# A change to a kernel

A Trainium2 kernel in raw Bass. Each change is traced through the code before it is run; then its result is given, and at the end why.

## The inputs

From the reference program:

~~~python
kernel_name = 'mk_adaln_d1_jaxref_r4_3e8f2e'
~~~

The reference program's inputs, by name, type and shape:

~~~text
L0_attn_x: float32 [4, 512, 512]
L0_attn_Wxproj: float32 [257, 512]
L0_attn_Winproj: float32 [128, 512]
L0_attn_Woutproj: float32 [512, 128]
L0_attn_conv_w: float32 [512, 1, 4]
L0_attn_conv_b: float32 [512]
L0_attn_A_log: float32 [128]
L0_attn_D: float32 [512]
L0_ffn_w_router: float32 [2, 512]
L0_ffn_w_fc: float32 [2, 2048, 512]
L0_ffn_w_proj: float32 [2, 512, 2048]
L0_c: float32 [4, 512]
L0_wmod: float32 [512, 3072]
~~~

## The kernel

This version passes the check below. Parts that the changes do not touch are left out, as marked.

~~~python
import concourse.bass as bass
from concourse import mybir
import numpy as np
from contextlib import ExitStack
F32 = mybir.dt.float32
F32R = mybir.dt.float32r
I32 = mybir.dt.int32
U32 = mybir.dt.uint32
ALU = mybir.AluOpType
ACT = mybir.ActivationFunctionType
P = 128
NB = 4
L = 512
DM = 512
S = 128
TAPS = 4
PAD = TAPS - 1
HID = 2048
NE = 2
TOK = NB * L
KT = DM // P
TJ = L // P
TILE = 256
SUB = TILE // P
NT = TOK // TILE + 1
ROWS = NT * TILE
HB = 256
# ... lines 28 to 34 stand in the diff
    def __init__(self, eng, sem):
        self.eng, self.sem, self.n = eng, sem, 0
    def mark(self, ins):
        ins.then_inc(self.sem, 1)
        self.n += 1
        return self.n
    def settle(self):
        self.eng.wait_ge(self.sem, self.n)
    def link(self, ins):
        self.mark(ins)
        self.settle()
def wait(eng, sem, count):
    if isinstance(count, int) and count <= 0:
        return
    eng.wait_ge(sem, count)
def build(nc, x, cT, wmod, wx, win, wout, conv_w, conv_b, A_log, Dvec, w_router, wffn, out):
    with ExitStack() as ctx:
        base = (nc.sbuf_base + 63) // 64 * 64
        def at(name, shape, dt, offset):
            return nc.alloc_sbuf_tensor_at(name, shape, dt, offset=base + offset)
        def sem(name):
            return ctx.enter_context(nc.semaphore(name))
        def psum(name):
# ... lines 58 to 64 stand in the diff
        AB = HM * TILE * 4
        o_a = o_acc + NT * SUB * DM * 4
        o_const = o_a + 5 * AB
        raw = at("raw", [P, CH, 512], F32, o_raw)
        Whi = at("Whi", [P, 2, CH, 512], F32R, o_whi)
# ... lines 70 to 72 left out
        acc = at("acc", [P, NT * SUB, DM], F32, o_acc)
        sorted_rows = at("sorted_rows", [P, NT * SUB, DM], F32, o_acc)
        alo = at("alo", [P, HM, TILE], F32R, o_a)
        ahi = at("ahi", [P, HM, TILE], F32R, o_a + AB)
# ... lines 77 to 85 stand in the diff
        def take(name, shape, dt=F32):
            o = cur[0]
            cur[0] += (int(np.prod(shape[1:])) * 4 + 31) // 32 * 32
# ... lines 89 to 95 stand in the diff
        lw = take("lw", [P, L])
        delta = take("delta", [P, L])
        dA = take("dA", [P, L])
        o_wr = cur[0]
        Bu = take("Bu", [P, L])
        hs = take("hs", [P, L])
        hT = take("hT", [P, KT, L + PAD])
        o_xc = cur[0]
# ... lines 104 to 126 stand in the diff
            o = cur[0]
            cur[0] += (int(np.prod(shape[1:])) * 4 + 31) // 32 * 32
            assert cur[0] <= top, cur[0] - top
            return at(name, shape, dt, o)
        ident = const("ident", [P, P])
# ... lines 132 to 138 stand in the diff
        cw = const("cw", [P, KT, TAPS])
        cb = const("cb", [P, KT])
        Dv = const("Dv", [P, KT])
# ... lines 142 to 149 stand in the diff
        ve = const("ve", [P, TJ])
        r0 = const("r0", [P, TJ])
# ... lines 152 to 155 left out
        st2 = const("st2", [P, TJ, 6])
        mv2 = const("mv2", [P, TJ, 2])
        ve2 = const("ve2", [P, TJ])
        r02 = const("r02", [P, TJ])
        lnv2 = const("lnv2", [P, TJ])
        tt2 = const("tt2", [P, TJ])
# ... lines 162 to 194 stand in the diff
        s_wm = [sem(f"wmod_landed{i}") for i in range(6)]
        s_small = sem("small_landed")
        s_wt = sem("mixer_weights_landed")
        s_wr = sem("router_landed")
        s_gbc = sem("ga_broadcast_landed")
        s_bc = sem("mod_broadcast_landed")
        s_md = sem("mod_stored")
        s_x = [sem(f"x_landed{b}") for b in range(NB)]
        s_raw = [sem("raw_fc_landed"), sem("raw_proj_landed")]
        s_xs = [sem(f"sorted_landed{i}") for i in range(NT)]
# ... lines 205 to 210 stand in the diff
        s_dconst = sem("dve_consts")
        s_sil = sem("silu_exp_done")
        s_silu = sem("silu_ready")
        s_mc = sem("mod_columns_done")
        s_cols = sem("mod_columns_ready")
# ... lines 216 to 225 stand in the diff
        s_l0 = sem("mixer_ln_step")
        s_r0 = sem("mixer_rstd_guess")
# ... lines 228 to 245 left out
        s_x2 = sem("x2_ready")
        s_ve2 = sem("expert_stats_ready")
# ... lines 248 to 251 left out
        s_lg = sem("margin_products_ready")
        s_h2m = sem("h2_scaled")
        s_h2 = sem("h2_ready_pool")
        s_h2d = sem("h2_ready_dve")
# ... lines 256 to 262 stand in the diff
        s_pos = sem("positions_ready")
        s_tid = sem("token_numbers_ready")
# ... lines 265 to 277 left out
        s_yy = [sem(f"y_done{s}") for s in range(SUB)]
        s_au = [sem("a_used0"), s_yy[SUB - 1]]
        s_yu = [sem(f"y_used{s}") for s in range(SUB)]
        s_fin = sem("final_steps")
        s_or = [sem(f"out_row_ready{s}") for s in range(SUB)]
        EARLY = {0: (0, 1, 2), 1: (3, 4, 5), 2: (6, 7)}
        DVE_H2 = (2, 3)
# ... lines 285 to 288 left out
        def _(sp):
            def load_wmod(n, row):
                sp.dma_start(wm[n][:, :, :], wmod[row]).then_inc(s_wm[n], 16)
            sp.dma_start(c_sb[:, :], cT).then_inc(s_c, 16)
            sp.dma_start(x_in[:, 0], x[0]).then_inc(s_x[0], 16)
            load_wmod(0, 1)
            load_wmod(1, 0)
            for dst, src in ((cw[:, :, :], conv_w), (cb[:, :], conv_b), (Dv[:, :], Dvec), (Al[:, :], A_log)):
                sp.dma_start(dst, src).then_inc(s_small, 16)
# ... lines 298 to 320 stand in the diff
                sp.wait_ge(s_x2, TJ * (b - 1))
                sp.dma_start(x_in[:, b % 2], x[b]).then_inc(s_x[b], 16)
            for i in range(2):
                sp.wait_ge(s_whi, 4 * i + 4)
                sp.wait_ge(s_wlo, 4 * i + 4)
                sp.dma_start(raw[:, 4 * i:4 * i + 4], wffn[1, :, 4 * i:4 * i + 4]).then_inc(s_raw[i], 16)
            sp.wait_ge(s_sc1, 16 * (NB * TJ + SUB))
            sp.wait_ge(s_x2, TJ * NB)
            for t in range(NT):
                sp.dma_start(sorted_rows[:, SUB * t:SUB * t + SUB],
                             rows_dram[TILE * t:TILE * t + TILE].rearrange("(s p) d -> p s d", p=P)).then_inc(s_xs[t], 16)
            with sp.Fori(2, NHB) as hb:
                for i in range(2):
                    sp.wait_ge(s_whi, CH * (hb - 1) + 4 * i + 4)
                    sp.wait_ge(s_wlo, CH * (hb - 1) + 4 * i + 4)
                    sp.dma_start(raw[:, 4 * i:4 * i + 4], wffn[hb, :, 4 * i:4 * i + 4]).then_inc(s_raw[i], 16)
# ... lines 337 to 393 stand in the diff
                    pool.wait_ge(s_n0, 2)
# ... lines 395 to 405 stand in the diff
                pool.indirect_dma_start(out=res_dram, out_offset=bass.IndirectOffsetOnAxis(ap=gapI[:, g:g + 1], axis=0),
                                        in_=gap[:, :], in_offset=None).then_inc(s_sc2, 16)
            pool.wait_ge(s_sc1, 16 * (NB * TJ + SUB))
# ... lines 409 to 421 stand in the diff
        def _(act):
            def guess1(b):
# ... lines 424 to 427 left out
            def normalize1(b):
                act.wait_ge(s_rs, b + 1)
                wait(act, s_zT, KT * b)
                for j in range(TJ):
                    act.activation(z[:, j, :], x_in[:, b % 2, j, :], ACT.Identity, bias=nm[:, j:j + 1],
                                   scale=rs[:, j:j + 1]).then_inc(s_z, 1)
            def modulate1(b):
                wait(act, s_cv, KT * b)
                wait(act, s_pb, 2 * b)
                for k in range(KT):
                    act.wait_ge(s_zT, KT * b + k + 1)
                    act.activation(hT[:, k, PAD:PAD + L], pT[k % 2][:, :], ACT.Identity,
                                   bias=cols[:, 0, k, b:b + 1], scale=cols[:, 1, k, b:b + 1]).then_inc(s_hT, 1)
# ... lines 441 to 458 left out
            def guess2(b):
                act.wait_ge(s_ve2, b + 1)
                act.activation(lnv2[:, :], ve2[:, :], ACT.Ln).then_inc(s_l2, 1)
                act.wait_ge(s_l2, b + 1)
                act.activation(r02[:, :], lnv2[:, :], ACT.Exp, scale=-0.5).then_inc(s_r2, 1)
            def normalize2(b):
# ... lines 465 to 480 stand in the diff
            act.wait_ge(s_c, 16)
            act.activation(sc[:, :], c_sb[:, :], ACT.Exp, scale=-1.0).then_inc(s_sil, 1)
            guess1(0)
# ... lines 484 to 490 stand in the diff
            log_part(0)
            act.wait_ge(s_An, 1)
# ... lines 493 to 499 stand in the diff
                    exp_minus_abs(b + 1)
                    log_part(b + 1)
# ... lines 502 to 507 left out
                if b + 2 < NB:
                    guess1(b + 2)
# ... lines 510 to 518 stand in the diff
            def high_rows(t):
                for s in range(SUB * t, SUB * t + SUB):
# ... lines 521 to 523 left out
            def job(hb, t):
                i = NT * hb + t
                for m in range(HM):
                    act.wait_ge(s_h[m], i + 1)
                    wait(act, s_q[m], i)
                    act.activation(relu_h[:, m, :], hP[m][:, 0:TILE], ACT.Relu).then_inc(s_relu[m], 1)
                for m in range(HM):
                    act.wait_ge(s_q[m], i + 1)
                    wait(act, s_au[m], i)
                    act.activation(ahi[:, m, :], twice_h[:, m, :], ACT.Square, scale=0.5).then_inc(s_ah[m], 1)
                    wait(act, s_al2[m], i)
                    act.activation(a_full[:, m, :], twice_h[:, m, :], ACT.Square, scale=0.5).then_inc(s_af[m], 1)
            high_rows(0)
# ... lines 537 to 545 stand in the diff
            with act.Fori(1, NHB - 1) as hb:
                job(hb, 0)
                act.wait_ge(s_yy[SUB - 1], NT * hb)
                for i in range(2):
                    with act.Fori(4 * i, 4 * i + 4) as c:
                        job(hb, c + 1)
                        act.wait_ge(s_raw[i], 16 * (hb + 2))
                        split(hb + 1, c)
            with act.Fori(0, NT) as t:
# ... lines 555 to 578 stand in the diff
                    for j in range(TJ):
                        if k == 0:
                            pe.wait_ge(s_z, TJ * b + j + 1)
                        mm = pe.transpose(pT[k % 2][:, P * j:P * j + P], z[:, j, P * k:P * k + P], ident[:, :])
                    mm.then_inc(s_zT, 1)
            def products(b):
                wait(pe, s_dl, b)
                for k in range(KT):
                    pe.wait_ge(s_hT, KT * b + k + 1)
                    mm = pe.matmul(pD[:, :], wdb[:, k, :], hT[:, k, PAD:PAD + L], start=(k == 0), stop=(k == KT - 1))
                mm.then_inc(s_pd, 1)
                wait(pe, s_hm, b)
                for n, bk in enumerate((pB, pC)):
                    for k in range(KT):
                        mm = pe.matmul(bk[:, :], wx_sb[:, k, S * n:S * n + S], hT[:, k, PAD:PAD + L],
# ... lines 594 to 600 left out
            def mixer_output(b):
# ... lines 602 to 604 left out
                for j in range(TJ):
# ... lines 606 to 611 left out
                    for m in range(KT):
                        mm = pe.matmul(pR[j % 2][:, P * m:P * m + P], xc[:, b % 2, m, tokens], diag[:, b, m, :],
                                       start=False, stop=(m == KT - 1))
                    mm.then_inc(s_y, 1)
            def prefix(b):
                pe.wait_ge(s_m1, b + 1)
                pe.wait_ge(s_x2, TJ * (b + 1))
# ... lines 619 to 637 stand in the diff
                mixer_output(b)
# ... lines 639 to 642 left out
            def transpose_rows(t):
                for s in range(SUB * t, SUB * t + SUB):
# ... lines 645 to 647 left out
                    for k in range(KT):
                        mm = pe.transpose(xP[s % 2][:, P * k:P * k + P], sorted_rows[:, s, P * k:P * k + P], ident[:, :])
                    mm.then_inc(s_xt, 1)
            PARTS = ((0, 0), (0, 1), (1, 0))
            W, XS, A = (Whi, Wlo), (XShi, XSlo), (ahi, alo)
# ... lines 653 to 730 left out
        def _(dve):
            own = Steps(dve, s_dve)
            def stats(rows, stt, mvt, vet, done):
                for j in range(TJ):
                    own.mark(dve.bn_stats(stt[:, j, :], rows(j)))
                own.settle()
                dve.sem_inc(s_pass, 1)
                for j in range(TJ):
                    own.mark(dve.bn_aggr(mvt[:, j, :], stt[:, j, :]))
                own.settle()
                dve.tensor_scalar(vet[:, :], mvt[:, :, 1], EPS, None, ALU.add).then_inc(done, 1)
# ... lines 742 to 756 left out
            def conv(b, tap, ks, done):
                for k in ks:
                    if tap == 0:
                        dve.wait_ge(s_y0, KT * b + k + 1)
                    else:
                        dve.wait_ge(s_dve, done[k])
                    ins = dve.scalar_tensor_tensor(xc[:, b % 2, k, :], hT[:, k, tap:tap + L],
                                                   cw[:, k, tap:tap + 1], xc[:, b % 2, k, :], ALU.mult, ALU.add)
                    if tap < PAD - 1:
                        done[k] = own.mark(ins)
                    else:
                        ins.then_inc(s_cv, 1)
# ... lines 769 to 774 left out
            def softplus(b):
                dve.wait_ge(s_lw, b + 1)
                own.link(dve.tensor_tensor(lw[:, :], lw[:, :], u[:, :], ALU.subtract))
                wait(dve, s_dA, b)
                dve.scalar_tensor_tensor(delta[:, :], pD[:, :], 0.0, lw[:, :], ALU.max, ALU.add).then_inc(s_dl, 1)
            def scan(b):
# ... lines 781 to 787 left out
                wait(dve, s_y, TJ * b)
                own.link(dve.tensor_tensor_scan(hs[:, :], dA[:, :], Bu[:, :], 0.0, ALU.mult, ALU.add))
                dve.wait_ge(s_pb, 2 * b + 2)
# ... lines 791 to 819 stand in the diff
                dve.wait_ge(s_m1, b + 1)
                own.link(dve.tensor_tensor(pos[:, :], m1[:, :], back[:, TJ * b:TJ * b + TJ], ALU.mult))
                own.link(dve.tensor_tensor(pos[:, :], pos[:, :], tokF[:, TJ * b:TJ * b + TJ], ALU.add))
# ... lines 823 to 826 left out
                dve.tensor_tensor(rank[:, :], rank[:, :], pR[0][:, 0:TJ], ALU.add).then_inc(s_rk, 1)
                dve.wait_ge(s_rk, b + 1)
                wait(dve, s_sc1, 16 * TJ * b)
                wait(dve, s_sc2, 16 * TJ * b)
# ... lines 831 to 859 stand in the diff
            dve.wait_ge(s_sil, 1)
# ... lines 861 to 870 stand in the diff
                if k < KT - 1:
# ... lines 872 to 902 stand in the diff
                wait(dve, s_sc2, 16 * TJ * b)
                taps = {}
# ... lines 905 to 914 left out
                if nxt:
                    conv(b + 1, 1, (2, 3), taps)
                    conv(b + 1, 2, range(KT), taps)
                stats2(b)
                if nxt:
# ... lines 920 to 944 stand in the diff
                    dve.wait_ge(s_xhi, s + 1)
                    dve.tensor_tensor(XSlo[:, :, P * s:P * s + P], xP[s % 2][:, :].rearrange("p (k t) -> p k t", k=KT),
                                      XShi[:, :, P * s:P * s + P].bitcast(F32), ALU.subtract).then_inc(s_xlo, 1)
            def twice(hb, t):
                i = NT * hb + t
                for m in range(HM):
                    dve.wait_ge(s_relu[m], i + 1)
                    wait(dve, s_af[m], i)
                    dve.tensor_tensor(twice_h[:, m, :], relu_h[:, m, :], hP[m][:, 0:TILE], ALU.add).then_inc(s_q[m], 1)
            def low(hb, t):
                i = NT * hb + t
                for m in range(HM):
                    dve.wait_ge(s_af[m], i + 1)
                    wait(dve, s_au[m], i)
                    dve.tensor_tensor(alo[:, m, :], a_full[:, m, :], ahi[:, m, :].bitcast(F32),
                                      ALU.subtract).then_inc(s_al2[m], 1)
            def accumulate(mode, hb, t):
                i = NT * hb + t
                for s in range(SUB):
                    dve.wait_ge(s_yy[s], i + 1)
                    sub = acc[:, bass.ds(SUB * t + s, 1), :].rearrange("p o d -> p (o d)")
                    if mode == "first":
                        dve.tensor_copy(sub, yP[s][:, :]).then_inc(s_yu[s], 1)
                    elif mode == "add":
                        dve.tensor_tensor(sub, sub, yP[s][:, :], ALU.add).then_inc(s_yu[s], 1)
                    else:
# ... lines 971 to 986 stand in the diff
                    low_rows(t + 1)
# ... lines 988 to 995 stand in the diff
                with dve.Fori(1, NT) as t:
                    twice(hb, t)
# ... lines 998 to 1007 stand in the diff
            accumulate("last", NHB - 1, NT - 1)
def kernel(**inputs):
# ... lines 1010 to 1012 left out
    def rows(m):
# ... lines 1014 to 1037 left out
~~~

## The check

Each version is built for the chip and then run in the instruction-level simulator with its race detector on. The run must end, and the outputs must be finite and agree with the reference within bounds. A version can fail by a data race, a semaphore race, a deadlock, NaN or inf, wrong values, a read of memory that it has not written, or a refusal by the build. The simulator fills memory that was never written with NaN and refuses most reads of bytes that still belong to an earlier tile.

## Change 1, to the kernel above

~~~diff
--- before.py
+++ after.py
@@ -28,7 +28,8 @@
 NHB = HID // HB
 HM = HB // P
 CH = 8
-ROW = 2 * DM + 8
+ROW = DM + 8
+MODW = 3 * DM + 8
 EPS = 1e-5
 NO_TOKEN = 2 * TOK - 1
 class Steps:
@@ -58,7 +59,7 @@
             return ctx.enter_context(nc.psum_tensor(name, [P, 512], F32))
         CHB = CH * 512 * 4
         o_raw, o_whi = 0, CHB
-        o_wlo = o_whi + CHB + TJ * ROW * 4
+        o_wlo = o_whi + CHB + 2 * TJ * ROW * 4
         o_xs = o_wlo + 2 * CHB
         XSB = KT * ROWS * 4
         o_acc = o_xs + 2 * XSB
@@ -77,9 +78,9 @@
         relu_h = at("relu_h", [P, HM, TILE], F32, o_a + 2 * AB)
         twice_h = at("twice_h", [P, HM, TILE], F32, o_a + 3 * AB)
         a_full = at("a_full", [P, HM, TILE], F32, o_a + 4 * AB)
-        res_row = [at(f"res_row{s}", [P, ROW], F32, o_raw + s * ROW * 4) for s in range(SUB)]
-        out_row = [at(f"out_row{s}", [P, DM], F32, o_raw + SUB * ROW * 4 + s * DM * 4) for s in range(SUB)]
-        res = at("res", [P, TJ, ROW], F32, o_whi + CHB)
+        res_row = [[at(f"res_row{o}_{s}", [P, ROW], F32, o_raw + (SUB * o + s) * ROW * 4) for s in range(SUB)] for o in range(2)]
+        gb_row = [[at(f"gb_row{o}_{s}", [P, DM], F32, o_whi + (SUB * o + s) * DM * 4) for s in range(SUB)] for o in range(2)]
+        res = at("res", [P, 2, TJ, ROW], F32, o_whi + CHB)
         z = at("z", [P, TJ, DM], F32, o_wlo + CHB)
         h2 = at("h2", [P, TJ, DM], F32, o_wlo + CHB + TJ * DM * 4)
         cur = [o_xs]
@@ -89,7 +90,7 @@
             assert cur[0] <= o_const, cur[0] - o_const
             return at(name, shape, dt, o)
         o_bc = cur[0]
-        bc = take("bc", [P, NB, 3, DM])
+        bc = take("bc", [P, NB, MODW])
         x_in = take("x_in", [P, 2, TJ, DM])
         u = take("u", [P, L])
         w1 = take("w1", [P, L])
@@ -104,23 +105,19 @@
         xc = take("xc", [P, 2, KT, L])
         diag = take("diag", [P, NB, KT, P])
         woutg = take("woutg", [P, NB, DM])
-        margin_w = take("margin_w", [P, NB, DM])
         wx_sb = take("wx_sb", [P, KT, 2 * S + 1])
         wdb = take("wdb", [P, KT, P])
         win_sb = take("win_sb", [P, KT, S])
         wout_sb = take("wout_sb", [P, DM])
-        gap = at("gap", [P, ROW], F32, o_a)
-        assert cur[0] <= o_a + 5 * AB
-        gap_over = cur[0] > o_a
-        if gap_over:
-            gap = take("gap2", [P, ROW])
+        junk = take("junk", [P, DM])
         slots = [o_bc, o_bc + KT * 2048, o_bc + 2 * KT * 2048, o_whi + CHB, o_whi + CHB + KT * 2048, o_xc + KT * 2048]
         wm = [at(f"wm{n}", [P, KT, 512], F32, o) for n, o in enumerate(slots)]
         wr = at("wr", [P, NE, DM], F32, o_wr)
         ga_bc = at("ga_bc", [P, NB, DM], F32, o_wlo + CHB + TJ * DM * 4)
+        row_sg = at("row_sg", [NB, DM], F32, o_wr - 3 * L * 4)
+        row_ab = at("row_ab", [NB, DM], F32, o_wr - 2 * L * 4)
         modrow = at("modrow", [NB, 4, DM], F32, o_raw)
-        row_sg = at("row_sg", [NB, DM], F32, o_raw + 4 * DM * 4)
-        row_ab = at("row_ab", [NB, DM], F32, o_raw + 5 * DM * 4)
+        packed = at("packed", [NB, MODW], F32, o_raw + 4 * DM * 4)
         cur = [o_const]
         top = 229368 - base
         def const(name, shape, dt=F32):
@@ -132,7 +129,7 @@
         before = const("before", [P, P])
         ones = const("ones", [P, P])
         wdiff = const("wdiff", [P, DM])
-        junk = const("junk", [P, DM])
+        gap = const("gap", [P, ROW])
         c_sb = const("c_sb", [P, KT * NB])
         sc = const("sc", [P, KT * NB])
         sct = const("sct", [P, KT * NB])
@@ -142,8 +139,6 @@
         Al = const("Al", [P, 1])
         Acol = const("Acol", [P, 1])
         cols = const("cols", [P, 3, KT, NB])
-        csg = const("csg", [P, KT * NB])
-        cab = const("cab", [P, KT * NB])
         Dga = const("Dga", [P, KT, NB])
         st = const("st", [P, TJ, 6])
         mv = const("mv", [P, TJ, 2])
@@ -162,33 +157,32 @@
         rs2 = const("rs2", [P, TJ])
         nm2 = const("nm2", [P, TJ])
         lg = const("lg", [P, TJ])
-        shift = const("shift", [P, NB])
         m1 = const("m1", [P, TJ])
         al = const("al", [P, TJ])
         eal = const("eal", [P, TJ])
-        topw = const("topw", [P, TJ])
+        den = const("den", [P, TJ])
         incl = const("incl", [P, TJ])
         rank = const("rank", [P, TJ])
         pos = const("pos", [P, TJ])
         run = const("run", [P, 1])
         posI = const("posI", [P, TJ], I32)
-        tokI = const("tokI", [P, NB * TJ], I32)
+        tokbat = const("tokbat", [P, NB * TJ, 2], I32)
         tokF = const("tokF", [P, NB * TJ])
         back = const("back", [P, NB * TJ])
         n0f = const("n0f", [P, 1])
         n0I = const("n0I", [P, 1], I32)
         gapf = const("gapf", [P, SUB])
         gapI = const("gapI", [P, SUB], I32)
-        idx_out = const("idx_out", [P, SUB], I32)
         bank = [psum(f"bank{i}") for i in range(8)]
         pT = bank[0:2]
         pB, pC, pD, pX = bank[2:6]
         pR = bank[6:8]
-        col_bank = [pX, pR[0], pR[1]]
         hP = bank[0:2]
         yP = bank[2:4]
         xP = bank[4:6]
-        mod_dram = nc.dram_tensor("mod_rows", [NB, 4 * DM], F32, kind="Internal").ap()
+        ga_dram = nc.dram_tensor("ga_rows", [NB, DM], F32, kind="Internal").ap()
+        gb_dram = nc.dram_tensor("gb_rows", [NB, DM], F32, kind="Internal").ap()
+        mod_dram = nc.dram_tensor("mod_rows", [NB, MODW], F32, kind="Internal").ap()
         rows_dram = nc.dram_tensor("sorted_tokens", [ROWS, DM], F32, kind="Internal").ap()
         res_dram = nc.dram_tensor("sorted_residuals", [ROWS, ROW], F32, kind="Internal").ap()
         s_c = sem("c_landed")
@@ -205,6 +199,7 @@
         s_rr = [sem(f"res_row_landed{i}") for i in range(SUB)]
         s_sc1 = sem("tokens_scattered")
         s_sc2 = sem("residuals_scattered")
+        s_gr = [sem(f"gb_row_landed{i}") for i in range(SUB)]
         s_out = [sem(f"out_scattered{i}") for i in range(SUB)]
         s_pass = sem("waits_passed")
         s_const = sem("pool_consts")
@@ -216,10 +211,10 @@
         s_mm = sem("mod_row_done")
         s_mr = sem("mod_row_ready")
         s_wdb = sem("delta_weights_ready")
+        s_Dga = sem("D_ga_ready")
         s_diag = sem("diagonals_ready")
         s_wd = sem("router_difference_ready")
         s_wg = sem("out_weights_ready")
-        s_mw = sem("margin_weights_ready")
         s_A = sem("A_exp_done")
         s_An = sem("A_ready")
         s_zz = sem("mixer_stats_ready")
@@ -256,7 +251,7 @@
         s_al = sem("margin_ready")
         s_ea = sem("margin_exp_ready")
         s_tw = sem("top_weight_ready")
-        s_gb = sem("gates_ready")
+        s_pad = sem("residual_padding_ready")
         s_m1 = sem("expert_mask_ready")
         s_pf = sem("prefix_counts_done")
         s_rk = sem("ranks_ready")
@@ -298,23 +293,23 @@
             for dst, src in ((wx_sb[:, :, :], wx), (win_sb[:, :, :], win), (wout_sb[:, :], wout)):
                 sp.dma_start(dst, src).then_inc(s_wt, 16)
             load_wmod(2, 2)
-            sp.dma_start(x_in[:, 1], x[1]).then_inc(s_x[1], 16)
             sp.dma_start(wr[:, :, :].rearrange("p e d -> p (e d)"),
                          w_router.rearrange("e d -> (e d)").partition_broadcast(P)).then_inc(s_wr, 16)
             load_wmod(3, 4)
+            sp.dma_start(x_in[:, 1], x[1]).then_inc(s_x[1], 16)
             load_wmod(4, 3)
             load_wmod(5, 5)
-            sp.wait_ge(s_mr, 1)
-            sp.dma_start(mod_dram[:, 0:DM], modrow[:, 0, :]).then_inc(s_md, 16)
+            sp.wait_ge(s_mr, 3)
+            sp.dma_start(ga_dram, modrow[:, 2, :]).then_inc(s_md, 16)
             sp.wait_ge(s_md, 16)
             for b in range(NB):
-                sp.dma_start(ga_bc[:, b, :], mod_dram[b, 0:DM].partition_broadcast(P)).then_inc(s_gbc, 16)
-            sp.wait_ge(s_mr, 4)
-            sp.dma_start(mod_dram[:, DM:4 * DM], modrow[:, 1:4, :].rearrange("b c d -> b (c d)")).then_inc(s_md, 16)
-            sp.wait_ge(s_md, 32)
+                sp.dma_start(ga_bc[:, b, :], ga_dram[b].partition_broadcast(P)).then_inc(s_gbc, 16)
+            sp.wait_ge(s_mr, 6)
+            sp.dma_start(mod_dram, packed[:, :]).then_inc(s_md, 16)
+            sp.dma_start(gb_dram, modrow[:, 3, :]).then_inc(s_md, 16)
+            sp.wait_ge(s_md, 48)
             for b in range(NB):
-                sp.dma_start(bc[:, b, :, :].rearrange("p c d -> p (c d)"),
-                             mod_dram[b, DM:4 * DM].partition_broadcast(P)).then_inc(s_bc, 16)
+                sp.dma_start(bc[:, b, :], mod_dram[b].partition_broadcast(P)).then_inc(s_bc, 16)
             for i in range(2):
                 sp.dma_start(raw[:, 4 * i:4 * i + 4], wffn[0][:, 4 * i:4 * i + 4]).then_inc(s_raw[i], 16)
             for b in range(2, NB):
@@ -337,57 +332,50 @@
             sp.wait_ge(s_whi, CH * NHB)
             sp.wait_ge(s_wlo, CH * NHB)
             sp.wait_ge(s_sc2, 16 * (NB * TJ + SUB))
-            def load_residual(t, s):
-                sp.dma_start(res_row[s][:, :], res_dram[bass.ds(TILE * t + P * s, P), :]).then_inc(s_rr[s], 16)
-            for s in range(SUB):
-                load_residual(0, s)
-            with sp.Fori(1, NT) as t:
+            for t in range(NT):
                 for s in range(SUB):
-                    sp.wait_ge(s_or[s], t)
-                    load_residual(t, s)
+                    wait(sp, s_out[s], 16 * (t - 1))
+                    sp.dma_start(res_row[t % 2][s][:, :], res_dram[TILE * t + P * s:TILE * t + P * s + P, :]).then_inc(s_rr[s], 16)
         @block.gpsimd
         def _(pool):
             pool.memset(ident[:, :], 0.0).then_inc(s_const, 1)
             pool.memset(before[:, :], 1.0).then_inc(s_const, 1)
-            pool.iota(tokI[:, :], pattern=[[P, NB * TJ]], base=0, channel_multiplier=1).then_inc(s_const, 1)
+            pool.iota(tokbat[:, :, 0], pattern=[[P, NB * TJ]], base=0, channel_multiplier=1).then_inc(s_const, 1)
+            pool.iota(tokbat[:, :, 1], pattern=[[1, NB], [0, TJ]], base=0, channel_multiplier=0).then_inc(s_const, 1)
             pool.memset(gap[:, :], 0.0).then_inc(s_const, 1)
-            pool.wait_ge(s_const, 4)
+            pool.wait_ge(s_const, 5)
             pool.affine_select(out=ident[:, :], in_=ident[:, :], compare_op=ALU.not_equal, fill=1.0, base=0,
                                pattern=[[-1, P]], channel_multiplier=1).then_inc(s_const, 1)
             pool.affine_select(out=before[:, :], in_=before[:, :], compare_op=ALU.is_gt, fill=0.0, base=0,
                                pattern=[[1, P]], channel_multiplier=-1).then_inc(s_const, 1)
-            pool.iota(gap[:, 2 * DM:2 * DM + 1].bitcast(I32), pattern=[[0, 1]], base=NO_TOKEN,
+            pool.iota(gap[:, DM + 1:DM + 2].bitcast(I32), pattern=[[0, 1]], base=NO_TOKEN,
                       channel_multiplier=0).then_inc(s_const, 1)
-            pool.wait_ge(s_const, 7)
+            pool.wait_ge(s_const, 8)
             pool.wait_ge(s_wt, 48)
             pool.wait_ge(s_gbc, 16 * NB)
             for b in range(NB):
                 pool.tensor_tensor(woutg[:, b, :], wout_sb[:, :], ga_bc[:, b, :], ALU.mult).then_inc(s_wg, 1)
-            pool.wait_ge(s_mr, 4)
-            pool.memset(res[:, :, 2 * DM:ROW], 0.0).then_inc(s_const, 1)
-            pool.wait_ge(s_const, 8)
-            pool.wait_ge(s_wd, 1)
+            pool.wait_ge(s_mr, 6)
+            pool.memset(res[:, :, :, DM:ROW], 0.0).then_inc(s_pad, 1)
+            pool.wait_ge(s_pad, 1)
             pool.wait_ge(s_bc, 16 * NB)
-            for b in range(NB):
-                pool.tensor_tensor(margin_w[:, b, :], bc[:, b, 0, :], wdiff[:, :], ALU.mult).then_inc(s_mw, 1)
             def low(hb, c):
                 pool.wait_ge(s_whi, CH * hb + c + 1)
                 pool.tensor_tensor(Wlo[:, hb % 2, c, :], raw[:, c, :], Whi[:, hb % 2, c, :].bitcast(F32),
                                    ALU.subtract).then_inc(s_wlo, 1)
             for b in range(NB):
-                wait(pool, s_sc2, 16 * TJ * b)
-                pool.tensor_copy(res[:, :, 2 * DM:2 * DM + 1].bitcast(I32),
-                                 tokI[:, TJ * b:TJ * b + TJ].rearrange("p (j o) -> p j o", o=1)).then_inc(s_tid, 1)
+                wait(pool, s_sc2, 16 * TJ * (b - 1))
+                pool.tensor_copy(res[:, b % 2, :, DM + 1:DM + 3].bitcast(I32), tokbat[:, TJ * b:TJ * b + TJ, :]).then_inc(s_tid, 1)
                 for n, j in enumerate(h2_by_pool(b)):
                     pool.wait_ge(s_lg, TJ * b + j + 1)
-                    pool.tensor_tensor(h2[:, j, :], h2[:, j, :], bc[:, b, 0, :], ALU.mult).then_inc(s_h2m, 1)
+                    pool.tensor_tensor(h2[:, j, :], h2[:, j, :], bc[:, b, 0:DM], ALU.mult).then_inc(s_h2m, 1)
                     pool.wait_ge(s_h2m, TJ * b + n + 1)
-                    pool.tensor_tensor(h2[:, j, :], h2[:, j, :], bc[:, b, 1, :], ALU.add).then_inc(s_h2, 1)
+                    pool.tensor_tensor(h2[:, j, :], h2[:, j, :], bc[:, b, DM:2 * DM], ALU.add).then_inc(s_h2, 1)
                 pool.wait_ge(s_pos, b + 1)
                 pool.wait_ge(s_h2, TJ * b + len(h2_by_pool(b)))
-                if b == NB - 1:
-                    pool.wait_ge(s_h2d, len(DVE_H2))
                 for j in range(TJ):
+                    if b == NB - 1 and j in DVE_H2:
+                        pool.wait_ge(s_h2d, DVE_H2.index(j) + 1)
                     pool.indirect_dma_start(out=rows_dram, out_offset=bass.IndirectOffsetOnAxis(ap=posI[:, j:j + 1], axis=0),
                                             in_=h2[:, j, :], in_offset=None).then_inc(s_sc1, 16)
                 if b == NB - 1:
@@ -395,11 +383,11 @@
                     for g in range(SUB):
                         pool.indirect_dma_start(out=rows_dram, out_offset=bass.IndirectOffsetOnAxis(ap=gapI[:, g:g + 1], axis=0),
                                                 in_=gap[:, 0:DM], in_offset=None).then_inc(s_sc1, 16)
-                pool.wait_ge(s_gb, TJ * (b + 1))
+                pool.wait_ge(s_tw, b + 1)
                 pool.wait_ge(s_tid, b + 1)
                 for j in range(TJ):
                     pool.indirect_dma_start(out=res_dram, out_offset=bass.IndirectOffsetOnAxis(ap=posI[:, j:j + 1], axis=0),
-                                            in_=res[:, j, :], in_offset=None).then_inc(s_sc2, 16)
+                                            in_=res[:, b % 2, j, :], in_offset=None).then_inc(s_sc2, 16)
                 for c in EARLY.get(b, ()):
                     low(0, c)
             for g in range(SUB):
@@ -409,13 +397,25 @@
             with pool.Fori(1, NHB) as hb:
                 with pool.Fori(0, CH) as c:
                     low(hb, c)
-            with pool.Fori(0, NT) as t:
+            def gather_gb(t):
+                for s in range(SUB):
+                    pool.wait_ge(s_rr[s], 16 * (t + 1))
+                    wait(pool, s_or[s], t - 1)
+                    pool.indirect_dma_start(out=gb_row[t % 2][s][:, :], out_offset=None, in_=gb_dram,
+                                            in_offset=bass.IndirectOffsetOnAxis(
+                                                ap=res_row[t % 2][s][:, DM + 2:DM + 3].bitcast(I32), axis=0)).then_inc(s_gr[s], 16)
+            pool.wait_ge(s_yy[SUB - 1], NT * (NHB - 1))
+            gather_gb(0)
+            gather_gb(1)
+            for t in range(NT):
                 for s in range(SUB):
                     pool.wait_ge(s_or[s], t + 1)
-                    pool.sem_inc(s_pass, 1)
-                    pool.indirect_dma_start(out=out, out_offset=bass.IndirectOffsetOnAxis(ap=idx_out[:, s:s + 1], axis=0),
-                                            in_=out_row[s][:, :], in_offset=None, bounds_check=TOK - 1,
+                    pool.indirect_dma_start(out=out, out_offset=bass.IndirectOffsetOnAxis(
+                                                ap=res_row[t % 2][s][:, DM + 1:DM + 2].bitcast(I32), axis=0),
+                                            in_=acc[:, SUB * t + s, :], in_offset=None, bounds_check=TOK - 1,
                                             oob_is_err=False).then_inc(s_out[s], 16)
+                if t + 2 < NT:
+                    gather_gb(t + 2)
             for s in range(SUB):
                 pool.wait_ge(s_out[s], 16 * NT)
         @block.scalar
@@ -465,16 +465,14 @@
                 act.wait_ge(s_rs2, b + 1)
                 wait(act, s_sc1, 16 * TJ * b)
                 for j in range(TJ):
-                    act.activation(h2[:, j, :], res[:, j, 0:DM], ACT.Identity, bias=nm2[:, j:j + 1],
+                    act.activation(h2[:, j, :], res[:, b % 2, j, 0:DM], ACT.Identity, bias=nm2[:, j:j + 1],
                                    scale=rs2[:, j:j + 1]).then_inc(s_z2, 1)
             def margin_exp(b):
                 act.wait_ge(s_al, b + 1)
                 act.activation(eal[:, :], al[:, :], ACT.Exp, scale=-1.0).then_inc(s_ea, 1)
-            def gates(b):
-                act.wait_ge(s_tw, b + 1)
-                for j in range(TJ):
-                    act.activation(res[:, j, DM:2 * DM], bc[:, b, 2, :], ACT.Identity,
-                                   scale=topw[:, j:j + 1]).then_inc(s_gb, 1)
+            def diagonals(b):
+                for k in range(KT):
+                    act.activation(diag[:, b, k, :], ident[:, :], ACT.Identity, scale=Dga[:, k, b:b + 1]).then_inc(s_diag, 1)
             def split(hb, c):
                 act.activation(Whi[:, hb % 2, c, :], raw[:, c, :], ACT.Copy).then_inc(s_whi, 1)
             act.preload_act_table_set("natural_log_exp_and_others")
@@ -484,7 +482,7 @@
             act.wait_ge(s_small, 64)
             act.activation(Acol[:, :], Al[:, :], ACT.Exp).then_inc(s_A, 1)
             normalize1(0)
-            act.wait_ge(s_cols, 2)
+            act.wait_ge(s_cols, 1)
             act.wait_ge(s_dconst, 1)
             modulate1(0)
             exp_minus_abs(0)
@@ -493,7 +491,10 @@
             decay(0)
             guess1(1)
             normalize1(1)
-            act.wait_ge(s_mr, 4)
+            act.wait_ge(s_const, 8)
+            act.wait_ge(s_Dga, KT)
+            diagonals(0)
+            act.wait_ge(s_mr, 6)
             for b in range(NB):
                 if b + 1 < NB:
                     modulate1(b + 1)
@@ -510,9 +511,8 @@
                 margin_exp(b)
                 if b + 2 < NB:
                     normalize1(b + 2)
-                if b == 0:
-                    act.wait_ge(s_bc, 16 * NB)
-                gates(b)
+                if b + 1 < NB:
+                    diagonals(b + 1)
                 for c in EARLY.get(b, ()):
                     act.wait_ge(s_raw[c // 4], 16)
                     split(0, c)
@@ -537,9 +537,9 @@
             for t in range(NT):
                 if t + 1 < NT:
                     high_rows(t + 1)
-                if t == 0:
+                job(0, t)
+                if t == 1:
                     act.wait_ge(s_sc2, 16 * (NB * TJ + SUB))
-                job(0, t)
                 if t > 0:
                     act.wait_ge(s_raw[(t - 1) // 4], 32)
                     split(1, t - 1)
@@ -555,24 +555,19 @@
                 job(NHB - 1, t)
         @block.tensor
         def _(pe):
-            def mod_columns(n):
-                pe.wait_ge(s_wm[n], 16)
-                for m in range(KT):
-                    o = NB * m
-                    for k in range(KT):
-                        mm = pe.matmul(col_bank[n][:, o:o + NB], wm[n][:, k, P * m:P * m + P], sc[:, NB * k:NB * k + NB],
-                                       start=(k == 0), stop=(k == KT - 1))
-                mm.then_inc(s_mc, 1)
-            def mod_rows(r, n):
-                if r < 2:
-                    pe.wait_ge(s_cols, r + 2)
-                else:
-                    pe.wait_ge(s_mr, r - 1)
-                pe.wait_ge(s_wm[n], 16)
+            def mod_row(r):
+                wait(pe, s_mr, r - 1)
+                pe.wait_ge(s_wm[r], 16)
                 for k in range(KT):
-                    mm = pe.matmul(pR[r % 2][0:NB, :], sc[:, NB * k:NB * k + NB], wm[n][:, k, :],
+                    mm = pe.matmul(pR[r % 2][0:NB, :], sc[:, NB * k:NB * k + NB], wm[r][:, k, :],
                                    start=(k == 0), stop=(k == KT - 1))
                 mm.then_inc(s_mm, 1)
+            def mod_columns(rows):
+                for n in rows:
+                    for k in range(KT):
+                        o = NB * (KT * n + k)
+                        mm = pe.transpose(pX[:, o:o + NB], modrow[0:NB, n, P * k:P * k + P], ident[0:NB, 0:NB])
+                mm.then_inc(s_mc, 1)
             def transposes1(b):
                 for k in range(KT):
                     wait(pe, s_hT, KT * b + k - 1)
@@ -619,19 +614,24 @@
                 pe.matmul(pR[0][:, 0:TJ], before[:, :], m1[:, :], start=True, stop=True).then_inc(s_pf, 1)
                 pe.matmul(pR[1][:, 0:TJ], ones[:, :], m1[:, :], start=True, stop=True).then_inc(s_pf, 1)
             pe.wait_ge(s_silu, 1)
-            mod_columns(0)
-            mod_columns(1)
-            pe.wait_ge(s_const, 7)
+            mod_row(0)
+            mod_row(1)
+            pe.wait_ge(s_const, 8)
+            pe.wait_ge(s_mr, 2)
+            mod_columns((0, 1))
+            mod_row(2)
             transposes1(0)
             pe.wait_ge(s_wdb, 1)
             products(0)
-            mod_columns(2)
-            mod_rows(0, 2)
+            pe.wait_ge(s_mr, 3)
             pe.wait_ge(s_cols, 1)
+            mod_columns((2,))
+            mod_row(3)
+            pe.wait_ge(s_cols, 2)
             state_product(0)
-            for r in range(1, 4):
-                mod_rows(r, r + 2)
-            pe.wait_ge(s_mr, 4)
+            mod_row(4)
+            mod_row(5)
+            pe.wait_ge(s_mr, 6)
             for b in range(NB):
                 if b + 1 < NB:
                     transposes1(b + 1)
@@ -791,29 +791,24 @@
                 dve.tensor_tensor(hs[:, :], hs[:, :], pC[:, :], ALU.mult).then_inc(s_hm, 1)
             def residual(b, j):
                 dve.wait_ge(s_y, TJ * b + j + 1)
-                dve.tensor_tensor(res[:, j, 0:DM], pR[j % 2][:, :], x_in[:, b % 2, j, :], ALU.add).then_inc(s_x2, 1)
+                dve.tensor_tensor(res[:, b % 2, j, 0:DM], pR[j % 2][:, :], x_in[:, b % 2, j, :], ALU.add).then_inc(s_x2, 1)
             def stats2(b):
                 dve.wait_ge(s_x2, TJ * (b + 1))
                 wait(dve, s_rs2, b)
-                stats(lambda j: res[:, j, 0:DM], st2, mv2, ve2, s_ve2)
+                stats(lambda j: res[:, b % 2, j, 0:DM], st2, mv2, ve2, s_ve2)
             def newton2(b):
                 dve.wait_ge(s_r2, b + 1)
                 dve.wait_ge(s_ve2, b + 1)
                 wait(dve, s_z2, TJ * b)
                 newton(ve2, r02, tt2, rs2, mv2, nm2, s_rs2)
             def margins(b):
-                if b == 0:
-                    dve.wait_ge(s_bc, 16 * NB)
-                    dve.wait_ge(s_mw, NB)
-                    for c in range(NB):
-                        own.link(dve.tensor_tensor_reduce(junk[:, :], bc[:, c, 1, :], wdiff[:, :], 1.0, 0.0, ALU.mult,
-                                                          ALU.add, shift[:, c:c + 1]))
+                dve.wait_ge(s_bc, 16 * NB)
                 for j in range(TJ):
                     dve.wait_ge(s_z2, TJ * b + j + 1)
-                    dve.tensor_tensor_reduce(junk[:, :], h2[:, j, :], margin_w[:, b, :], 1.0, 0.0, ALU.mult, ALU.add,
+                    dve.tensor_tensor_reduce(junk[:, :], h2[:, j, :], bc[:, b, 2 * DM:3 * DM], 1.0, 0.0, ALU.mult, ALU.add,
                                              lg[:, j:j + 1]).then_inc(s_lg, 1)
                     dve.wait_ge(s_lg, TJ * b + j + 1)
-                own.link(dve.tensor_scalar(lg[:, :], lg[:, :], shift[:, b:b + 1], None, ALU.add))
+                own.link(dve.tensor_scalar(lg[:, :], lg[:, :], bc[:, b, 3 * DM:3 * DM + 1], None, ALU.add))
                 dve.tensor_scalar(m1[:, :], lg[:, :], 0.0, None, ALU.is_gt).then_inc(s_m1, 1)
                 dve.scalar_tensor_tensor(al[:, :], lg[:, :], -1.0, lg[:, :], ALU.mult, ALU.max).then_inc(s_al, 1)
             def positions(b):
@@ -831,29 +826,23 @@
                 dve.tensor_tensor(posI[:, :], pos[:, :], rank[:, :], ALU.subtract).then_inc(s_pos, 1)
             def top_weight(b):
                 dve.wait_ge(s_ea, b + 1)
-                wait(dve, s_gb, TJ * b)
-                own.link(dve.tensor_scalar(topw[:, :], eal[:, :], 1.0, None, ALU.add))
-                dve.reciprocal(topw[:, :], topw[:, :]).then_inc(s_tw, 1)
+                own.link(dve.tensor_scalar(den[:, :], eal[:, :], 1.0, None, ALU.add))
+                dve.wait_ge(s_pad, 1)
+                dve.reciprocal(res[:, b % 2, :, DM:DM + 1], den[:, :].rearrange("p (j o) -> p j o", o=1)).then_inc(s_tw, 1)
             def clamp(g, sg, ab, signal):
                 own.link(dve.tensor_scalar(sg, g, 0.0, 2.0, ALU.is_ge, ALU.mult))
                 own.link(dve.scalar_tensor_tensor(ab, g, -1.0, g, ALU.mult, ALU.max))
                 own.link(dve.tensor_scalar(ab, ab, 0.25, None, ALU.max))
                 dve.scalar_tensor_tensor(g, sg, -1.0, ab, ALU.add, ALU.mult).then_inc(signal, 1)
-            def mod_column(col, n, one):
-                dve.wait_ge(s_mc, n + 1)
-                return dve.tensor_scalar(cols[:, col, :, :].rearrange("p k b -> p (k b)"),
-                                         col_bank[n][:, 0:KT * NB], one, None, ALU.add)
-            def mod_row(r, one, clamped):
+            def mod_row(r, dst, one):
                 dve.wait_ge(s_mm, r + 1)
-                ins = dve.tensor_scalar(modrow[0:NB, r, :], pR[r % 2][0:NB, :], one, None, ALU.add)
-                if clamped:
-                    own.link(ins)
-                    clamp(modrow[0:NB, r, :], row_sg[0:NB, :], row_ab[0:NB, :], s_mr)
-                else:
-                    ins.then_inc(s_mr, 1)
-            def diagonals(b):
-                for k in range(KT):
-                    dve.tensor_scalar(diag[:, b, k, :], ident[:, :], Dga[:, k, b:b + 1], None, ALU.mult).then_inc(s_diag, 1)
+                return dve.tensor_scalar(dst, pR[r % 2][0:NB, :], one, None, ALU.add)
+            def clamp_row(n):
+                clamp(modrow[0:NB, n, :], row_sg[0:NB, :], row_ab[0:NB, :], s_mr)
+            def columns(lo, hi, n):
+                dve.wait_ge(s_mc, n)
+                return dve.tensor_copy(cols[:, lo:hi, :, :].rearrange("p n k b -> p (n k b)"),
+                                       pX[:, KT * NB * lo:KT * NB * hi])
             own.mark(dve.memset(ones[:, :], 1.0))
             own.mark(dve.memset(run[:, :], 0.0))
             dve.memset(hT[:, :, 0:PAD], 0.0).then_inc(s_dconst, 1)
@@ -861,10 +850,11 @@
             own.link(dve.tensor_scalar(sct[:, :], sc[:, :], 1.0, None, ALU.add))
             own.link(dve.reciprocal(sct[:, :], sct[:, :]))
             dve.tensor_tensor(sc[:, :], c_sb[:, :], sct[:, :], ALU.mult).then_inc(s_silu, 1)
+            dve.memset(packed[:, 3 * DM:MODW], 0.0).then_inc(s_dconst, 1)
             stats1(0)
             newton1(0)
-            mod_column(1, 0, 1.0).then_inc(s_cols, 1)
-            mod_column(0, 1, 0.0).then_inc(s_cols, 1)
+            mod_row(0, modrow[0:NB, 1, :], 1.0).then_inc(s_mr, 1)
+            mod_row(1, modrow[0:NB, 0, :], 0.0).then_inc(s_mr, 1)
             dve.wait_ge(s_wt, 48)
             for k in range(KT):
                 ins = dve.tensor_scalar(wdb[:, k, :], ones[:, :], wx_sb[:, k, 2 * S:2 * S + 1], None, ALU.mult)
@@ -872,31 +862,36 @@
                     own.mark(ins)
                 else:
                     ins.then_inc(s_wdb, 1)
+            columns(0, 2, 1).then_inc(s_cols, 1)
+            own.link(mod_row(2, modrow[0:NB, 2, :], 0.0))
+            clamp_row(2)
             dve.wait_ge(s_A, 1)
             dve.tensor_scalar(Acol[:, :], Acol[:, :], -1.0, None, ALU.mult).then_inc(s_An, 1)
             taps = {}
-            for tap in range(PAD):
-                conv(0, tap, range(KT), taps)
-            own.link(mod_column(2, 2, 0.0))
-            clamp(cols[:, 2, :, :].rearrange("p k b -> p (k b)"), csg[:, :], cab[:, :], s_cols)
+            conv(0, 0, range(KT), taps)
             softplus_residue(0)
-            dve.wait_ge(s_cols, 3)
+            conv(0, 1, range(KT), taps)
+            softplus(0)
+            conv(0, 2, range(KT), taps)
+            columns(2, 3, 2).then_inc(s_cols, 1)
+            dve.wait_ge(s_cols, 2)
             for k in range(KT):
-                own.mark(dve.tensor_scalar(Dga[:, k, :], cols[:, 2, k, :], Dv[:, k:k + 1], None, ALU.mult))
-            softplus(0)
-            mod_row(0, 0.0, True)
-            dve.wait_ge(s_const, 7)
-            diagonals(0)
+                dve.tensor_scalar(Dga[:, k, :], cols[:, 2, k, :], Dv[:, k:k + 1], None, ALU.mult).then_inc(s_Dga, 1)
             dve.wait_ge(s_wr, 16)
-            dve.tensor_tensor(wdiff[:, :], wr[:, 1, :], wr[:, 0, :], ALU.subtract).then_inc(s_wd, 1)
+            own.link(dve.tensor_tensor(wdiff[:, :], wr[:, 1, :], wr[:, 0, :], ALU.subtract))
+            dve.wait_ge(s_dconst, 2)
+            own.link(mod_row(3, packed[0:NB, 0:DM], 1.0))
+            dve.tensor_tensor(packed[0:NB, 2 * DM:3 * DM], packed[0:NB, 0:DM], wdiff[0:NB, :], ALU.mult).then_inc(s_mr, 1)
             stats1(1)
             newton1(1)
-            mod_row(1, 1.0, False)
-            mod_row(2, 0.0, False)
-            mod_row(3, 0.0, True)
-            own.link(dve.tensor_copy(tokF[:, :], tokI[:, :]))
+            own.link(mod_row(4, packed[0:NB, DM:2 * DM], 0.0))
+            dve.tensor_tensor_reduce(junk[0:NB, :], packed[0:NB, DM:2 * DM], wdiff[0:NB, :], 1.0, 0.0, ALU.mult,
+                                     ALU.add, packed[0:NB, 3 * DM:3 * DM + 1]).then_inc(s_mr, 1)
+            dve.wait_ge(s_mr, 5)
+            own.link(mod_row(5, modrow[0:NB, 3, :], 0.0))
+            clamp_row(3)
+            own.link(dve.tensor_copy(tokF[:, :], tokbat[:, :, 0]))
             own.link(dve.tensor_scalar(back[:, :], tokF[:, :], -1.0, float(ROWS - 1), ALU.mult, ALU.add))
-            dve.wait_ge(s_wd, 1)
             for b in range(NB):
                 nxt = b + 1 < NB
                 scan(b)
@@ -920,25 +915,21 @@
                     softplus_residue(b + 1)
                     softplus(b + 1)
                 newton2(b)
-                if b == 0:
-                    for c in range(1, NB):
-                        diagonals(c)
                 if b + 2 < NB:
                     stats1(b + 2)
                 margins(b)
                 if b + 2 < NB:
                     newton1(b + 2)
-                if b == NB - 1:
-                    for n, j in enumerate(DVE_H2):
-                        dve.wait_ge(s_lg, TJ * b + j + 1)
-                        own.link(dve.tensor_tensor(h2[:, j, :], h2[:, j, :], bc[:, b, 0, :], ALU.mult))
-                        dve.tensor_tensor(h2[:, j, :], h2[:, j, :], bc[:, b, 1, :], ALU.add).then_inc(s_h2d, 1)
                 positions(b)
                 if b == NB - 1:
                     own.link(dve.tensor_scalar(n0f[:, :], run[:, :], -1.0, float(TOK), ALU.mult, ALU.add))
                     dve.tensor_copy(n0I[:, :], n0f[:, :]).then_inc(s_n0, 1)
                     own.link(dve.tensor_scalar(gapf[:, :], tokF[:, 0:SUB], n0f[:, 0:1], None, ALU.add))
                     dve.tensor_copy(gapI[:, :], gapf[:, :]).then_inc(s_n0, 1)
+                    for j in DVE_H2:
+                        dve.wait_ge(s_lg, TJ * b + j + 1)
+                        own.link(dve.tensor_tensor(h2[:, j, :], h2[:, j, :], bc[:, b, 0:DM], ALU.mult))
+                        dve.tensor_tensor(h2[:, j, :], h2[:, j, :], bc[:, b, DM:2 * DM], ALU.add).then_inc(s_h2d, 1)
                 top_weight(b)
             def low_rows(t):
                 for s in range(SUB * t, SUB * t + SUB):
@@ -971,16 +962,16 @@
                         dve.tensor_tensor(sub, sub, yP[s][:, :], ALU.add).then_inc(s_yu[s], 1)
                         dve.wait_ge(s_yu[s], i + 1)
                         dve.wait_ge(s_rr[s], 16 * (t + 1))
-                        wait(dve, s_out[s], 16 * t)
-                        dve.tensor_tensor(sub, sub, res_row[s][:, DM:2 * DM], ALU.mult).then_inc(s_fin, 1)
-                        dve.tensor_copy(idx_out[:, s:s + 1], res_row[s][:, 2 * DM:2 * DM + 1].bitcast(I32)).then_inc(s_fin, 1)
-                        dve.wait_ge(s_fin, 2 * (SUB * t + s + 1))
-                        dve.tensor_tensor(out_row[s][:, :], sub, res_row[s][:, 0:DM], ALU.add).then_inc(s_or[s], 1)
+                        dve.wait_ge(s_gr[s], 16 * (t + 1))
+                        row = res_row[t % 2][s]
+                        dve.scalar_tensor_tensor(sub, sub, row[:, DM:DM + 1], gb_row[t % 2][s][:, :], ALU.mult,
+                                                 ALU.mult).then_inc(s_fin, 1)
+                        dve.wait_ge(s_fin, SUB * t + s + 1)
+                        dve.tensor_tensor(sub, sub, row[:, 0:DM], ALU.add).then_inc(s_or[s], 1)
             def finish_block(mode, hb):
                 twice(hb, 0)
                 accumulate(mode, hb - 1, NT - 1)
                 low(hb, 0)
-            dve.wait_ge(s_gb, NB * TJ)
             low_rows(0)
             for t in range(NT):
                 if t + 1 < NT:
@@ -988,8 +979,6 @@
                 twice(0, t)
                 if t > 0:
                     accumulate("first", 0, t - 1)
-                if t == 0:
-                    dve.wait_ge(s_sc2, 16 * (NB * TJ + SUB))
                 low(0, t)
             finish_block("first", 1)
             with dve.Fori(1, NHB - 1) as hb:
@@ -998,10 +987,7 @@
                     accumulate("add", hb, t - 1)
                     low(hb, t)
                 finish_block("add", hb + 1)
-            twice(NHB - 1, 1)
-            accumulate("last", NHB - 1, 0)
-            low(NHB - 1, 1)
-            with dve.Fori(2, NT) as t:
+            for t in range(1, NT):
                 twice(NHB - 1, t)
                 accumulate("last", NHB - 1, t - 1)
                 low(NHB - 1, t)
~~~

### Trace

1. Hunks in order.
 - ROW drops to 520 floats and MODW is 1544. `o_wlo` moves with `res`, now [P,2,TJ,ROW].
 - `res_row` and `gb_row` become two-deep, in the raw and Whi space. `out_row` goes.
 - `bc` is [P,NB,MODW]. `margin_w` goes, `junk` moves to the take area, `gap` to const.
 - `row_sg` and `row_ab` move to `o_wr - 3*L*4` and `o_wr - 2*L*4`. `packed` sits in raw after `modrow`.
 - Consts: `csg`, `cab`, `shift`, `topw`, `idx_out` go; `den` and `tokbat` come. DRAM gains `ga_dram` and `gb_dram`.
 - Semaphores: `s_gr`, `s_Dga`, `s_pad` come; `s_mw`, `s_gb` go.
 - SP: place of the `x_in[:, 1]` load, stores, broadcasts, residual loads with a new wait.
 - Pool: `tokbat`, padding, double-buffered scatter, `gather_gb`, scatter from `acc`.
 - ACT: `diagonals` moves in, `gates` goes.
 - PE: all six modulation rows as rows; columns by transpose into pX.
 - DVE: row order, `packed`, margins from `bc`, reciprocal into `res`, new last accumulate.

2. Space. `res` is 2·4·520·4 = 16640 bytes against 16512, so later offsets move by 128. Consts: gap for junk +32, csg and cab −128, shift −32, tokbat +64, idx_out −32, which is −96. Net growth is 32 bytes; the full total involves lines left out and cannot be formed. modrow plus packed is 8192 + 6176 = 14368, inside raw's 16384. wm0 to wm2 take 24576 of bc's 24704; wm3 and wm4 take 16384 of res's 16640.

3. Do the wm overlays outlive their readers' waits? `res` padding waits `s_mr` 6, and so does the store that precedes the `bc` broadcasts. `s_mr` reaches 1 and 2 (rows 0, 1), 3 (clamp_row(2)), 4 (packed product), 5 (reduce), 6 (clamp_row(3)). All six matmul groups have been read by then. Closed by `sp.wait_ge(s_mr, 6)` for `bc`, `pool.wait_ge(s_mr, 6)` for the `res` padding and `act.wait_ge(s_mr, 6)` for wm5, which lies in `xc`.

4. Startup order, looking for a cycle. PE: rows 0 and 1, `s_mr` 2, columns, row 2, transposes1(0), products(0), `s_mr` 3, `s_cols` 1, column 2, row 3, `s_cols` 2, state product, rows 4 and 5. DVE: rows 0 and 1, wdb, columns(0,2,1), row 2 and its clamp, then convs and `columns(2, 3, 2)` needing `s_mc` 2. PE reaches `s_mc` 2 from `s_mr` 3, which DVE gave earlier. ACT's `s_Dga` wait sits after normalize1(1), whose newton1(1) DVE issues after the Dga lines. No cycle in the printed lines. Pool's `s_const` is 5, then 8, matching five and three increments.

5. Operands. `pe.transpose(pX[:, o:o + NB], modrow[0:NB, n, ...], ident[0:NB, 0:NB])` is a 4-partition input giving 128 by 4; legal. The packed operations start at partition 0 on both sides, so no quadrant mismatch. The reciprocal writes SBUF.

6. `row_sg` and `row_ab`: which live tensors are there? Takes run lw, delta, dA, then `o_wr`, each 2048 bytes. So `row_sg` is lw and `row_ab` is delta, partitions 0 to 3. clamp_row(2) runs before `softplus(0)`. clamp_row(3) runs after it: softplus(0) writes delta, then `clamp_row(3)` writes `ab` over delta[0:4], and only then comes `scan(0)`. lw is dead by that time. Is delta dead too?

7. Delta's readers. The body of scan before the recurrence is left out, as is decay. A tensor product with a PSUM bank cannot come from Pool, which the Trainium skill bars from PSUM, and ACTIVATE takes only a per-partition scale, so any product of delta with pB or pX must be on DVE. No printed DVE line between softplus(0) and clamp_row(3) reads delta. If scan forms Bu from delta, batch 0 uses clamped gate magnitudes on four state rows, a likely wrong value that only the final comparison shows. ACT's decay(0) also reads delta; newton1(1) stands between, and ACT issues guess1(1) after decay(0). Whether `log_part(0)` can write lw during clamp_row(2) depends on its left-out waits.

8. Mixer scatter. Pool now waits `wait(pool, s_sc2, 16 * TJ * (b - 1))` while batch b−1's four scatters may be in flight. For b = 2 the threshold is 64. Could batch 1's increments help meet it? positions(1) on DVE held `wait(dve, s_sc2, 16 * TJ * b)` at 64 before `s_pos` 2, and Pool scatters batch 1 only after `s_pos` 2. The first 64 were complete before the next began. Closed by that DVE wait.

9. Residual loads, first trips. SP: `for t in range(NT): for s in range(SUB): wait(sp, s_out[s], 16 * (t - 1))`, then a DMA with `.then_inc(s_rr[s], 16)`. At t = 0 the count is −16 and at t = 1 it is 0; `wait` returns without waiting for both. SP therefore issues res_row[0][0], res_row[0][1], res_row[1][0], res_row[1][1] with nothing between. Semaphore `s_rr[0]` has two DMAs in flight, and so has `s_rr[1]`.

10. Who waits for the first? `gather_gb(0)` has `pool.wait_ge(s_rr[s], 16 * (t + 1))`, that is 16, then reads the index `res_row[0][s][:, DM + 2:DM + 3]`. Can load 1 help reach 16? The Trainium skill's DMA page says a DMA's increment is one +1 per participating engine, that DMAs of one issuing queue are not ordered by it, and that with two in flight on one semaphore a wait for the first can pass on the second's early completions. Up to 15 parts of load 0 plus some of load 1 make 16. The removed code had `sp.wait_ge(s_or[s], t)` before load t, leaving one load outstanding per semaphore. Nothing printed replaces it for t = 1.

11. The same in the gathers. `gather_gb(0)` then `gather_gb(1)` each increment `s_gr[s]` by 16. The second call waits only for `s_rr[s]` 32, as `wait(pool, s_or[s], t - 1)` returns at t = 1. DVE's `dve.wait_ge(s_gr[s], 16 * (t + 1))` at t = 0 is 16 with both gathers possibly in flight.

12. Middle and last trips. At t = 2 SP waits `s_out[s]` 16; scatter 1 may already be in flight on `s_out[s]`, since Pool issues it on `s_or[s]` 2 with no wait for scatter 0. So 16 can be met by a mixture there too. At t = NT − 1 = 8 the threshold is 112 with the same overlap. Only the final `16 * NT` wait is a full total.

13. gb_row placement: Whi[:,0], whose last use is block NHB − 2 = 6; Pool waits `s_yy[SUB - 1]` at NT·7 first. Closed by that wait.

14. Weighing. Steps 9 to 12 give waits that different DMAs' increments can meet; the unwaited issue of loads 0 and 1 stands in straight-line SP code, independent of data. Step 7's clobbered delta is a probable wrong value that would be seen only when outputs are compared, after the run. A data race over lw or delta is possible but rests on left-out lines. The forecast is a semaphore race, most likely on `s_rr` or `s_gr`.

Verdict before the run: it fails with a semaphore race (chance of passing: 8 in 100).

### Result

The version read memory that it had not written, or went out of bounds.

~~~text
RuntimeError: Attempt to read data for sbuf tensor delta_77 (id: 34) accessed memory that's potentially conflicting with
  - row_ab_99 (line 55, 
~~~

## Trying a fix

Steps 6 and 7 found it: `delta_77` (id 34) is live beneath `row_ab_99`; line 55 is in the cut conflict entry. `modrow` rows 0 and 1, spent once `columns(0, 2, 1)` passes, can serve as scratch. Steps 9 to 12 need a semaphore per slot.

~~~diff
--- before.py
+++ after.py
@@ -115,6 +115,4 @@
         wr = at("wr", [P, NE, DM], F32, o_wr)
         ga_bc = at("ga_bc", [P, NB, DM], F32, o_wlo + CHB + TJ * DM * 4)
-        row_sg = at("row_sg", [NB, DM], F32, o_wr - 3 * L * 4)
-        row_ab = at("row_ab", [NB, DM], F32, o_wr - 2 * L * 4)
         modrow = at("modrow", [NB, 4, DM], F32, o_raw)
         packed = at("packed", [NB, MODW], F32, o_raw + 4 * DM * 4)
@@ -197,9 +195,9 @@
         s_raw = [sem("raw_fc_landed"), sem("raw_proj_landed")]
         s_xs = [sem(f"sorted_landed{i}") for i in range(NT)]
-        s_rr = [sem(f"res_row_landed{i}") for i in range(SUB)]
+        s_rr = [[sem(f"res_row_landed{o}_{i}") for i in range(SUB)] for o in range(2)]
         s_sc1 = sem("tokens_scattered")
         s_sc2 = sem("residuals_scattered")
-        s_gr = [sem(f"gb_row_landed{i}") for i in range(SUB)]
-        s_out = [sem(f"out_scattered{i}") for i in range(SUB)]
+        s_gr = [[sem(f"gb_row_landed{o}_{i}") for i in range(SUB)] for o in range(2)]
+        s_out = [[sem(f"out_scattered{o}_{i}") for i in range(SUB)] for o in range(2)]
         s_pass = sem("waits_passed")
         s_const = sem("pool_consts")
@@ -335,6 +333,6 @@
             for t in range(NT):
                 for s in range(SUB):
-                    wait(sp, s_out[s], 16 * (t - 1))
-                    sp.dma_start(res_row[t % 2][s][:, :], res_dram[TILE * t + P * s:TILE * t + P * s + P, :]).then_inc(s_rr[s], 16)
+                    wait(sp, s_out[t % 2][s], 16 * (t // 2))
+                    sp.dma_start(res_row[t % 2][s][:, :], res_dram[TILE * t + P * s:TILE * t + P * s + P, :]).then_inc(s_rr[t % 2][s], 16)
         @block.gpsimd
         def _(pool):
@@ -400,9 +398,9 @@
             def gather_gb(t):
                 for s in range(SUB):
-                    pool.wait_ge(s_rr[s], 16 * (t + 1))
+                    pool.wait_ge(s_rr[t % 2][s], 16 * (t // 2 + 1))
                     wait(pool, s_or[s], t - 1)
                     pool.indirect_dma_start(out=gb_row[t % 2][s][:, :], out_offset=None, in_=gb_dram,
                                             in_offset=bass.IndirectOffsetOnAxis(
-                                                ap=res_row[t % 2][s][:, DM + 2:DM + 3].bitcast(I32), axis=0)).then_inc(s_gr[s], 16)
+                                                ap=res_row[t % 2][s][:, DM + 2:DM + 3].bitcast(I32), axis=0)).then_inc(s_gr[t % 2][s], 16)
             pool.wait_ge(s_yy[SUB - 1], NT * (NHB - 1))
             gather_gb(0)
@@ -414,9 +412,10 @@
                                                 ap=res_row[t % 2][s][:, DM + 1:DM + 2].bitcast(I32), axis=0),
                                             in_=acc[:, SUB * t + s, :], in_offset=None, bounds_check=TOK - 1,
-                                            oob_is_err=False).then_inc(s_out[s], 16)
+                                            oob_is_err=False).then_inc(s_out[t % 2][s], 16)
                 if t + 2 < NT:
                     gather_gb(t + 2)
             for s in range(SUB):
-                pool.wait_ge(s_out[s], 16 * NT)
+                for o in range(2):
+                    pool.wait_ge(s_out[o][s], 16 * ((NT + 1 - o) // 2))
         @block.scalar
         def _(act):
@@ -839,5 +838,5 @@
                 return dve.tensor_scalar(dst, pR[r % 2][0:NB, :], one, None, ALU.add)
             def clamp_row(n):
-                clamp(modrow[0:NB, n, :], row_sg[0:NB, :], row_ab[0:NB, :], s_mr)
+                clamp(modrow[0:NB, n, :], modrow[0:NB, 0, :], modrow[0:NB, 1, :], s_mr)
             def columns(lo, hi, n):
                 dve.wait_ge(s_mc, n)
@@ -962,6 +961,6 @@
                         dve.tensor_tensor(sub, sub, yP[s][:, :], ALU.add).then_inc(s_yu[s], 1)
                         dve.wait_ge(s_yu[s], i + 1)
-                        dve.wait_ge(s_rr[s], 16 * (t + 1))
-                        dve.wait_ge(s_gr[s], 16 * (t + 1))
+                        dve.wait_ge(s_rr[t % 2][s], 16 * (t // 2 + 1))
+                        dve.wait_ge(s_gr[t % 2][s], 16 * (t // 2 + 1))
                         row = res_row[t % 2][s]
                         dve.scalar_tensor_tensor(sub, sub, row[:, DM:DM + 1], gb_row[t % 2][s][:, :], ALU.mult,
~~~

The clamps no longer touch `lw` or `delta`, and `s_mc` orders the transposes of rows 0 and 1 before their reuse. Each parity of `s_rr`, `s_gr` and `s_out` then has one DMA outstanding; the final totals are 80 and 64. Six more semaphores are taken. Left-out lines may still hide a wrong count or another overlay, so a pass is somewhat more likely than not. Chance of passing: 64 in 100.

The patched version passed the check.

The pass confirms the patch as a whole; it was not run on a chip, and no hunk ran alone. It cures the refused read and gives up nothing of the change. The first line "Steps 9 to 12 need a semaphore per slot" is false for step 12: `gather_gb(t + 2)` already kept one scatter outstanding on each `s_out[s]` at every wait of SP. Only scatters 7 and 8 can overlap, and the one wait that counts them is the full final total, so splitting that semaphore was not needed.

## Why change 1 failed

The rule is the check's: most reads of bytes that belong to another tensor are refused. Before the change the two scratch rows sat in raw space just after `modrow`, at `o_raw + 4 * DM * 4` and beyond, clear of the state tensors; `packed` took that place.

If the refused reader is in `scan(0)`, a chip would likely read gate magnitudes in four state rows: wrong values for batch 0.

The trace in hindsight. Steps 6 and 7 found the overwrite, yet step 7 called it something "only the final comparison shows". Step 14 repeated that false claim, and its forecast of a semaphore race was wrong for this run. The check's own text says that most such reads are refused, and `scan(0)` precedes every residual load that step 14 ranked above it.

Step 12 is false. After scatter 0, Pool runs `gather_gb(2)`, which waits for load 2, and SP issues load 2 only after `s_out[s]` 16. Scatter 1 therefore follows the completion of scatter 0, and the same chain holds for later loads, the threshold of 112 included.

Steps 9 to 11 stand by the Trainium skill's DMA page on two DMAs in flight sharing one semaphore: the second's increments are ordered neither after the wait nor after the increments that it counts. The failing run stopped earlier and did not test them. The patched version lacks that fault, since `s_rr` and `s_gr` have one semaphore per parity.

To carry over. When scratch rows are moved onto a named tensor's bytes, list each use of the scratch against that tensor's last write and next read; where a write of the scratch falls between them, this checker refuses most such reads before any comparison of values.
